# A change to a kernel

A Trainium2 kernel in raw Bass. Each change is traced through the code before it is run; then its result is given, and at the end why.

## The inputs

From the reference program:

~~~python
kernel_name = 'mk_xattn_seq_d2_seqx_r2_c9be3d'
~~~

The reference program's inputs, by name, type and shape:

~~~text
x: float32 [8, 100, 512]
ctx_1024: float32 [8, 722, 512]
L0_xattn_wq: float32 [512, 512]
L0_xattn_bq: float32 [512]
L0_xattn_wk: float32 [512, 512]
L0_xattn_bk: float32 [512]
L0_xattn_wv: float32 [512, 512]
L0_xattn_bv: float32 [512]
L0_xattn_wo: float32 [512, 512]
L0_xattn_bo: float32 [512]
L0_xattn_ln1_g: float32 [512]
L0_xattn_ln1_b: float32 [512]
L0_xattn_ln2_g: float32 [512]
L0_xattn_ln2_b: float32 [512]
L0_xattn_w1: float32 [512, 2048]
L0_xattn_b1: float32 [2048]
L0_xattn_w2: float32 [2048, 512]
L0_xattn_b2: float32 [512]
L1_xattn_Wq: float32 [512, 1024]
L1_xattn_Wk: float32 [512, 1024]
L1_xattn_Wv: float32 [512, 1024]
L1_xattn_Wfc: float32 [1024, 512]
L1_xattn_gamma: float32 [512]
L1_xattn_beta: float32 [512]
~~~

## The kernel

This version passes the check below. Parts that the changes do not touch are left out, as marked.

~~~python
import math
from contextlib import ExitStack
import concourse.bass as bass
from concourse import mybir
P = 128
B, SQ, SK, E = 8, 100, 722, 512
ROWS = B * SQ
ET = E // P
KT = -(-SK // P)
KROWS = [min(P, SK - P * t) for t in range(KT)]
# ... lines 11 to 17 stand in the diff
FT = FF // P
WS = 256.0
NCB = 4
HG = 4
# ... lines 22 to 27 left out
class Scope:
# ... lines 29 to 39 left out
    def ps(self, name, shape, dt=F32):
        return self.stack.enter_context(self.nc.psum_tensor(f"{self.name}_{name}", shape, dt))
    def sem(self, name):
        self.sems.append(self.nc.alloc_semaphore(f"{self.name}_{name}"))
# ... lines 44 to 62 left out
    def __init__(self, sc, jobs, rooms=()):
# ... lines 64 to 82 left out
def rows_stage(nc, name, ident16, res_d, w=None, lhs=(), res=None, bias=None, norm=None, keep=None, store=None, xT=None,
# ... lines 84 to 86 left out
    with Scope(nc, name) as sc:
# ... lines 88 to 209 left out
        def _(pool):
# ... lines 211 to 214 left out
            for i in range(-2, RT):
# ... lines 216 to 222 left out
                if T >= 0 and norm:
# ... lines 224 to 230 left out
                    pool.tensor_tensor(z[:r, T], z[:r, T], b_row[:r], ALU.add).then_inc(normed, 1)
        @blk.scalar
        def _(act):
            for T, r in enumerate(RROWS):
# ... lines 235 to 238 left out
                if xT is not None:
# ... lines 240 to 242 left out
                    act.copy(hi[:r, T % 3], z[:r, T]).then_inc(hi_made, 1)
# ... lines 244 to 246 left out
def mlp_up(nc, ident16, x_d, x1_d, xT, w_o, w_first, w, m_tiles, x1, b2_row, bias_col, scale, outT, vectors, b2_d, split, room, split_rooms):
    kt = xT.shape[2]
    late = range(EARLY, RT)
    with Scope(nc, "mlp_up") as sc:
# ... lines 251 to 255 left out
        f16_row = lambda i: flat[:, 12 * E + E * i:12 * E + E * (i + 1)]
        bo_row, g_row, b_row = (f32_row(i) for i in range(3))
        z = {T: f32_row(3 + i) for i, T in enumerate(late)}
# ... lines 259 to 265 stand in the diff
         rstd_made, centred, scaled, normed, part_hi_made, part_lo_made, turned, turn_copied) = (sc.sem(n) for n in (
             "power_set", "bo_loaded", "g_loaded", "b_loaded", "x1_loaded", "b2_loaded", "row_ready", "biased", "summed",
             "stats_made", "mv_made", "var_made", "rstd_made", "centred", "scaled", "normed", "part_hi_made", "part_lo_made",
             "turned", "turn_copied"))
        x_loaded = {T: sc.sem(f"x_loaded{T}") for T in late}
        blk = sc.block()
# ... lines 272 to 278 stand in the diff
            for T in late:
                sp.dma_start(x1[:RROWS[T], T], x_d[ROW0[T]:ROW0[T] + RROWS[T], :]).then_inc(x_loaded[T], 16)
            bo_d, g_d, b_d = vectors
            sp.dma_start(bo_row, bo_d.partition_broadcast(P)).then_inc(bo_loaded, 16)
# ... lines 283 to 285 left out
            sp.dma_start(x1[:, :EARLY], x1_d[:P * EARLY, :].rearrange("(t p) e -> p t e", p=P)).then_inc(x1_loaded, 16)
# ... lines 287 to 355 left out
        def _(dve):
            dve.memset(half_power[:], -0.5).then_inc(power_set, 1)
            for u, (m, n) in enumerate(uses):
                cols = slice(n * QHALF, (n + 1) * QHALF)
# ... lines 360 to 385 left out
        def _(pool):
            pool.wait_ge(power_set, 1)
            pool.wait_ge(bo_loaded, 16)
            for T in late:
                r = RROWS[T]
                pool.wait_ge(x_loaded[T], 16)
                pool.tensor_tensor(x1[:r, T], x1[:r, T], bo_row[:r], ALU.add).then_inc(biased, 1)
            pool.wait_ge(b_loaded, 16)
            for T in late:
# ... lines 395 to 398 left out
                pool.tensor_tensor(z[T][:r], z[T][:r], b_row[:r], ALU.add).then_inc(normed, 1)
class Slots:
    def __init__(self, layer):
        self.layer = layer
# ... lines 403 to 416 left out
        self.by_vector = (1, 5)
        self.out_hi_t, self.out_lo_t, self.out_t = (10, 12, 14) if layer == 0 else (7, 8, 9)
# ... lines 419 to 432 stand in the diff
        base = (s - self.units + 1) * self.n + j - ahead
# ... lines 434 to 445 stand in the diff
                T = self.row_tile(self.units - 1 if proj else self.units if scores else self.units + 1, j, self.row_turn)
                if T is not None:
                    uses.append(("row", T))
        return uses
    def kind(self, s):
        return (s // self.per + 1 < B if isinstance(s, int) else True, s < self.units, 1 <= s <= self.units, s >= 2)
    def misc_count(self, s, use):
        uses = [self.misc(*self.kind(q)) for q in range(s + 1)]
        if self.layer == 0:
            uses[0] = [("ctx", t) for t in range(KT)] + [("max", self.groups - 1)]
        return sum(len(u) for u in uses[:-1]) + uses[-1].index(use) + 1
def attention(nc, layer, ctx_d, ctxT_d, q_d, w_k, w_v, kb_col, vb_row, ident, ident16, eps, score_bias, outT,
              next_weights, queries, room=None, room_first=None, opening=None, closing=None):
    sl = Slots(layer)
    NG, NH, U = sl.groups, sl.heads, sl.units
    DK = 32 if layer == 0 else 64
    HPT = P // DK
    MR = 96 if layer == 0 else 64
    VC = 2 * DK + 1
    OC = VC if layer == 0 else DK + 1
# ... lines 466 to 472 left out
    with Scope(nc, f"attn{layer}") as sc:
# ... lines 474 to 501 left out
        late = sc.sb if layer == 0 else carve
        pv_sb = late("pv_sb", [P, 2, HG, OC])
        orecip = sc.sb("orecip", [P, 2, HG])
        o32 = late("o32", [P, E])
        oparts = late("oparts", [P, 2, E], F16)
# ... lines 507 to 510 left out
        if layer == 0:
            osum = sc.sb("osum", [P, HG, DK])
# ... lines 513 to 573 left out
        misc16 = misc32[:].bitcast(F16)
# ... lines 575 to 577 left out
        (proj_ready, proj_freed, k_hi_made, v_hi_made, max_ready, max_made, nm_hi_made, nm_made,
         misc_ready, misc_freed, sc_ready, exp_made, p_hi_made, pv_ready, pv_copied, recip_made,
         o_summed, o_normed, o_made, o_hi_made, o_lo_made) = (sc.sem(n) for n in (
             "proj_ready", "proj_freed", "k_hi_made", "v_hi_made", "max_ready", "max_made",
             "nm_hi_made", "nm_made", "misc_ready", "misc_freed", "sc_ready", "exp_made", "p_hi_made",
             "pv_ready", "pv_copied", "recip_made", "o_summed", "o_normed", "o_made",
             "o_hi_made", "o_lo_made"))
        p_lo_made = [sc.sem(f"p_lo_made{i}") for i in range(2)]
        stacked = [sc.sem(f"stacked{i}") for i in range(2)]
        q_loaded = [sc.sem(f"q_loaded{i}") for i in range(2)]
        ctxT_moved = [sc.sem(f"ctxT_moved{i}") for i in range(2)]
# ... lines 589 to 595 stand in the diff
            mid_loaded = [sc.sem(f"mid_loaded{T}") for T in range(EARLY)]
            mid_stored = [sc.sem(f"mid_stored{T}") for T in range(EARLY)]
            (bo_loaded, g2_loaded, b2_loaded, b1_loaded, mid_biased, mid_stats_made, mid_mv_made, mid_var_made,
             mid_rstd_made, mid_centred, mid_normed, mid_hi_made, mid_lo_made) = (sc.sem(n) for n in (
                 "bo_loaded", "g2_loaded", "b2_loaded", "b1_loaded", "mid_biased", "mid_stats_made",
                 "mid_mv_made", "mid_var_made", "mid_rstd_made", "mid_centred", "mid_normed", "mid_hi_made",
# ... lines 602 to 614 left out
        if layer == 0:
            c_loaded = [sc.sem(f"c_loaded{i}") for i in range(NCB)]
            c_hi_made, c_lo_made, k_lo_made = (sc.sem(n) for n in ("c_hi_made", "c_lo_made", "k_lo_made"))
# ... lines 618 to 648 left out
        def row_use(T):
            return NPROJ * (U - 1) + sl.row_place[T]
# ... lines 651 to 657 left out
        def lo_count(u, g, t):
            return (u * NG + g) * (KT // 2) + (t // 2 + 1)
        def prob_lo(eng, u, g, t):
            r = KROWS[t]
            eng.wait_ge(p_hi_made, (u * NG + g) * KT + (t + 1))
            eng.tensor_tensor(probs[:r, g % 2, 1, t, :HG * SQ], p32[:r, t % 3, :], probs[:r, g % 2, 0, t, :HG * SQ],
                              ALU.subtract).then_inc(p_lo_made[t % 2], 1)
# ... lines 665 to 668 left out
        def _(sp):
            def load_ctx_tile(b, t):
                n, r = ring(b, t), KROWS[t]
                if n is not None and n >= NCB:
                    used = n - NCB + (0 if n < 2 * NCB else KT - NCB if n < 3 * NCB else 2 * (KT - NCB)) + 1
                    sp.wait_ge(c_lo_made, used)
                    sp.wait_ge(stats_made, used)
                dst, sem, _count = context_tile(b, t)
                sp.dma_start(dst[:r], ctx_d[b, P * t:P * t + r, :]).then_inc(sem, 16)
# ... lines 678 to 697 left out
            def load_q(u, par, b):
# ... lines 699 to 703 left out
                else:
                    part = lambda a: q_d[a, h0:h0 + NH, :, bass.ds(b * SQ, SQ)].rearrange("h p r -> p h r")
# ... lines 706 to 712 left out
            def load_mid(T):
                sp.dma_start(mid[T], x_d[ROW0[T]:ROW0[T] + P, :]).then_inc(mid_loaded[T], 16)
            def store_mid(T):
                sp.wait_ge(proj_freed, row_use(T) + 1)
                sp.dma_start(x1_d[ROW0[T]:ROW0[T] + P, :], mid[T]).then_inc(mid_stored[T], 16)
# ... lines 718 to 733 left out
            def stack_k(u, par, i):
                if layer == 0:
                    sp.wait_ge(k_lo_made, 4 * u + 2 * i + 2)
                else:
                    sp.wait_ge(proj_freed, NPROJ * u + (4 * i + 4))
                tiles = slice(2 * i, 2 * i + 2)
                for j in range(HPT):
                    heads = slice(2 * HPT * i + j, 2 * HPT * (i + 1), HPT)
                    part = lambda a: knat[DK * j:DK * j + DK, tiles, a, :]
                    if layer == 0:
                        for row, a in enumerate((0, 1, 0)):
                            sp.dma_start(kstack[0][DK * row:DK * row + DK, par, heads, :], part(a)).then_inc(stacked[i], 16)
                    else:
                        sp.dma_start(kstack[0][:DK, par, heads, :], part(0)).then_inc(stacked[i], 16)
                        sp.dma_start(kstack[0][DK:, par, heads, :], part(1)).then_inc(stacked[i], 16)
                        sp.dma_start(kstack[1][:DK, par, heads, :], part(0)).then_inc(stacked[i], 16)
            def first_queries(tiles):
                sp.wait_ge(q_lo_made, 2 * tiles.stop)
                for j in range(HPT):
                    heads = slice(HPT * tiles.start + j, HPT * tiles.stop, HPT)
                    for row, a in enumerate((0, 0, 1)):
                        sp.dma_start(qstack[0][DK * row:DK * row + DK, 0, heads, :],
                                     qT[DK * j:DK * j + DK, a, tiles, 0, :SQ]).then_inc(q_first[tiles.start], 16)
# ... lines 757 to 763 left out
            if layer == 0:
                def unit(u, prep):
                    if u == U - 1:
                        sp.wait_ge(proj_ready, NPROJ * u)
                        sp.wait_ge(ctxT_moved[0], 16 * (B // 2))
                        load_mid(0)
                        sp.wait_ge(proj_freed, NPROJ * (u - 1) + 8)
                        sp.dma_start(bo_row, mid_vectors[0].partition_broadcast(P)).then_inc(bo_loaded, 16)
                        sp.dma_start(g2_row, mid_vectors[1].partition_broadcast(P)).then_inc(g2_loaded, 16)
                    load_q(u, u % 2, u)
                    if u == U - 1:
                        sp.dma_start(b2_row, mid_vectors[2].partition_broadcast(P)).then_inc(b2_loaded, 16)
                        load_mid(1)
                        sp.wait_ge(c_lo_made, KT * B)
                        sp.wait_ge(stats_made, KT * B)
# ... lines 779 to 785 stand in the diff
                    if u == U - 1:
                        store_mid(0)
                        sp.wait_ge(mid_stored[0], 16)
                        sp.wait_ge(mid_centred, 1)
                        load_mid(3)
# ... lines 791 to 800 stand in the diff
                    if prep:
                        store_rstd(u + 1)
                    if u + 2 < U:
                        load_ctx_tile(u + 2, 2)
                        load_ctx_tile(u + 2, 3)
                    if prep:
# ... lines 807 to 825 left out
                for t in range(NCB, KT):
                    load_ctx_tile(1, t)
                for i in range(2):
                    stack_k(0, 0, i)
                first_queries(slice(0, 1))
                first_queries(slice(1, 2))
                store_rstd(1)
                for t in range(NCB):
                    load_ctx_tile(2, t)
                load_rrow(1)
# ... lines 836 to 841 stand in the diff
                def unit(u, prep):
                    load_q(u, u % 2, u // 2)
# ... lines 844 to 849 left out
                    stack_k(u, u % 2, 0)
# ... lines 851 to 861 left out
            for u in range(1 - layer, U):
                unit(u, sl.kind(u)[0])
# ... lines 864 to 870 stand in the diff
                sp.wait_ge(b1_loaded, 16)
                for T in range(1, EARLY):
                    sp.wait_ge(mid_stored[T], 16)
# ... lines 874 to 887 left out
        def _(pe):
            def misc_wait(s, use, first=False):
                if not first:
                    pe.wait_ge(misc_freed, sl.misc_count(s, use) - 1)
            def ctx_transposes(b, t):
                r = KROWS[t]
                pe.wait_ge(c_lo_made, b * KT + (t + 1))
                misc_wait(b - 1, ("ctx", t), first=(b == 1 and t == 0))
# ... lines 896 to 930 left out
            def max_scores(u, par, g, hh):
                n_use = (u * NG + g) * HG + hh
# ... lines 933 to 936 left out
                elif hh == 0 and g == 0:
                    pe.wait_ge(q_loaded[par], 16 * NQ * (u // 2 if layer == 0 and par == 0 else u // 2 + 1))
                if h % (2 * HPT) == 0:
                    pe.wait_ge(stacked[h // (2 * HPT)], 16 * NSTACK * (u + 1))
                if n_use >= 1:
                    pe.wait_ge(max_made, n_use - 1 if closing_max(u, g) else n_use)
                if closing_max(u, g) and (g, hh) == (1, 1):
                    pe.wait_ge(proj_freed, row_use(EARLY - 1) + 1)
                kr = MR if layer == 0 else P
                for n in range(2):
                    last = pe.matmul(max_banks(u, g, hh)[:SQ, n, :HALF], qstack[0][:kr, par, h, :],
                                     kstack[0][:kr, par, h, n * HALF:(n + 1) * HALF], start=True, stop=True)
                last.then_inc(max_ready, 1)
            def max_transposes(s, G1, g):
                pe.wait_ge(nm_made, G1)
                misc_wait(s, ("max", g), first=(layer == 1 and s == 0))
                pe.transpose(misc16[:, :SQ], nmax_parts[:SQ, :], ident16[:SQ, :SQ]).then_inc(misc_ready, 1)
            def scores(s, u, par, g, t):
                n_use = (u * NG + g) * KT + t
                r = KROWS[t]
                if u == 0 and g == 1 and t == 0:
                    pe.wait_ge(onehot_placed[0], 16 * (NG - 1))
                if u == 1 and g == 0 and t == 0:
                    pe.wait_ge(onehot_placed[1], 16 * NG)
                if t == 0:
                    pe.wait_ge(misc_freed, sl.misc_count(s, ("max", g - 1)) if g else sl.misc_count(s - 1, ("max", NG - 1)))
# ... lines 963 to 975 left out
            def times_v(u, par, g, hh):
                G = u * NG + g
                if hh == 0:
                    for i in range(2):
                        pe.wait_ge(p_lo_made[i], (G + 1) * (KT // 2))
                    if g == 0:
                        pe.wait_ge(proj_freed, use(u, NPROJ - 1) + 1)
# ... lines 983 to 988 left out
                for t in range(KT):
                    r = KROWS[t]
                    v = vbuf[:r, par, t, h, :]
                    ph, pl = (probs[:r, g % 2, a, t, hh * SQ:hh * SQ + P] for a in range(2))
# ... lines 993 to 996 left out
                    else:
                        pe.matmul(p_pv[:, o:o + OC], ph, v[:, :OC], start=first, stop=False)
                        pe.matmul(p_pv[:, o:o + DK], ph, v[:, OC:], start=False, stop=False)
# ... lines 1000 to 1010 stand in the diff
            def row_products(T):
                r0, r = ROW0[T], RROWS[T]
# ... lines 1013 to 1018 stand in the diff
                    for i, (a, b) in enumerate(PARTS):
                        last = pe.matmul(p_proj[:r, row_use(T) % 2, :], outT[0][:, a, k, r0:r0 + r], next_weights[0][1 + b][:, k, :],
                                         start=(k + i == 0), stop=(k == ET - 1 and i == 2))
                last.then_inc(proj_ready, 1)
            def row_turn(s, T):
                r = RROWS[T]
                pe.wait_ge(mid_lo_made, T + 1)
                misc_wait(s, ("row", T))
# ... lines 1027 to 1030 left out
                last.then_inc(misc_ready, 1)
            def close_rows(T, half):
                r0, r = ROW0[T], RROWS[T]
                if T == 0 and half == 0:
                    pe.wait_ge(next_lo_made, ET * len(next_weights))
                    pe.wait_ge(proj_freed, NPROJ * U - 1)
                    pe.wait_ge(misc_freed, sl.misc_count(U - 1, ("out", 0)))
                if T == 1 and half == 0:
                    pe.wait_ge(proj_freed, NPROJ * U)
                if T == 2 and half == 0:
                    pe.wait_ge(max_made, U * NG * HG)
                if T >= 4 and half == 0:
                    pe.wait_ge(rows_summed, T - 3)
                if T == RT - 1:
                    pe.wait_ge(misc_freed, sl.misc_count(U + half, ("out", 0)))
                _src, w_hi, w_lo = next_weights[half]
                for k in range(ET):
                    for i, (a, b) in enumerate(PARTS):
                        last = pe.matmul(row_bank(T)[:r], outT[half][:, a, k, r0:r0 + r], (w_hi, w_lo)[b][:, k, :],
                                         start=(half == 0 and k + i == 0), stop=(half == 1 and k == ET - 1 and i == 2))
                if half == 1:
                    last.then_inc(rows_ready, 1)
# ... lines 1053 to 1059 stand in the diff
                if g == NG - 1 and proj and t == MAX_T:
                    max_transposes(s, s * NG + 1, g)
            def step(s, par, b, cpar, kind):
                prep, proj, has_scores, outs = kind
                for j in range(sl.n):
                    g, t = divmod(j, KT)
                    if g < NG - 1 and has_scores and t < HG:
                        max_scores(s - 1, 1 - par, g + 1, t)
                    if g == NG - 1 and proj and t < HG:
# ... lines 1069 to 1145 left out
            def turn(i):
# ... lines 1147 to 1150 left out
                src = cparts[:, i % 2] if i < KT else x_stage[:, (i - KT) % 2]
# ... lines 1152 to 1213 left out
        def _(act):
            def ctx_hi(b, t):
                r, n = KROWS[t], b * KT + t
                src, sem, count = context_tile(b, t)
# ... lines 1218 to 1240 left out
            def ctx_copy(b, t):
# ... lines 1242 to 1246 left out
                act.copy(ctxT[:, b % 2, :, :, P * t:P * t + r],
                         misc16.rearrange("p (a k s) -> p a k s", a=2, k=ET)[:, :, :, :r]).then_inc(misc_freed, 1)
            def k_hi(u, m):
                act.wait_ge(proj_freed, use(u, 2 * m + 1) + 1)
# ... lines 1251 to 1253 left out
            def evacuate(u, par, a):
                if a < 8 and layer == 0:
                    return
                if a < 8:
                    m, n = divmod(a, 2)
                    cols = slice(n * HALF, (n + 1) * HALF)
                    src = p_proj[:, a % 2, :HALF]
# ... lines 1261 to 1263 left out
                    act.activation(knat[:, m, 0, cols], src, ACT.Identity, scale=1.0 / WS).then_inc(k_hi_made, 1)
                else:
# ... lines 1266 to 1270 left out
                    if t == 0 and not (isinstance(u, int) and u < 2):
                        act.wait_ge(pv_ready, (u - 1) * NG)
                    act.activation(vbuf[:r, par, t, :, 0:DK], p_proj[:r, use(u, a) % 2, :].rearrange("p (h d) -> p h d", d=DK),
                                   ACT.Identity, scale=rstd[:r, par, t:t + 1] if layer == 0 else 1.0 / WS).then_inc(v_hi_made, 1)
            def out_hi(s):
                act.wait_ge(o_made, (s - 1) * NG)
# ... lines 1277 to 1282 stand in the diff
                if T >= 2:
                    act.wait_ge(misc_ready, sl.misc_count(U - 1 + (sl.row_base[T - 2] + sl.row_turn) // NSLOT, ("row", T - 2)))
                else:
                    act.wait_ge(misc_ready, sl.misc_count(U - 2, ("ctx", KT - 2 + T)))
                act.copy(cparts[:r, T % 2, 0, :], mid_z[T % 2][:r]).then_inc(mid_hi_made, 1)
            def row_copy(T):
                r0, r = ROW0[T], RROWS[T]
                act.wait_ge(misc_ready, sl.misc_count(U - 1 + (sl.row_base[T] + sl.row_turn) // NSLOT, ("row", T)))
                act.copy(outT[0][:, :, :, r0:r0 + r],
                         misc16.rearrange("p (a k s) -> p a k s", a=2, k=ET)[:, :, :, :r]).then_inc(misc_freed, 1)
            def step(s, par, b, cpar, kind):
                prep, proj, has_scores, outs = kind
                for j in range(sl.n):
                    g, t = divmod(j, KT)
                    if has_scores:
                        exp(s - 1, g, t)
                        if j > 0:
                            prob_hi(s - 1, *divmod(j - 1, KT))
                    if layer == 0 and prep:
                        if j in sl.c_hi:
                            ctx_hi(b + 1, sl.c_hi[j])
                        if j in sl.ctx and sl.ctx[j] not in sl.by_vector:
# ... lines 1305 to 1311 stand in the diff
                        act.wait_ge(next_loaded[ET * i + k], 16)
                        if i == 1:
# ... lines 1314 to 1329 left out
            def weight_hi(n, k):
                act.wait_ge(w_centred, ET * n + (k + 1))
                act.copy(weights[n][:, 0, k], wg[n % 2][:, k]).then_inc(w_hi_made, 1)
# ... lines 1333 to 1399 left out
        def _(dve):
            def ctx_stats(b, t):
                r = KROWS[t]
                src, sem, count = context_tile(b, t)
# ... lines 1404 to 1412 left out
            def ctx_lo(b, t):
                r, n = KROWS[t], b * KT + t
                src = context_tile(b, t)[0]
# ... lines 1416 to 1449 left out
            def place_max(s, use, par, g):
                dve.wait_ge(misc_ready, sl.misc_count(s, use))
                src = misc16[MR:MR + 2 * HG, :SQ].rearrange("p (o q) -> p o q", o=1).to_broadcast([2 * HG, HG, SQ])
                dve.tensor_copy(qstack[-1][MR:MR + 2 * HG, par, HG * g:HG * g + HG, :], src).then_inc(misc_freed, 1)
            def evacuate(u, par, a):
                if a < 8:
                    m, n = divmod(a, 2)
                    cols = slice(n * HALF, (n + 1) * HALF)
                    if layer == 0:
# ... lines 1459 to 1461 left out
                        if n == 0 and 4 * u + m >= 2:
                            dve.wait_ge(k_hi_made, 4 * u + (m - 1))
                            dve.wait_ge(k_lo_made, 4 * u + (m - 1))
                        dve.tensor_tensor(kscaled[:, m % 2, cols], p_proj[:, use(u, a) % 2, :HALF], rrow[:, par, cols],
                                          ALU.mult).then_inc(proj_freed, 1)
                    else:
                        dve.wait_ge(k_hi_made, 8 * u + (a + 1))
                        dve.scalar_tensor_tensor(knat[:, m, 1, cols], p_proj[:, a % 2, :HALF], 1.0 / WS, knat[:, m, 0, cols],
                                                 ALU.mult, ALU.subtract).then_inc(proj_freed, 1)
                else:
# ... lines 1472 to 1474 left out
                    dve.scalar_tensor_tensor(vbuf[:r, par, t, :, DK + 1:], p_proj[:r, use(u, a) % 2, :].rearrange("p (h d) -> p h d", d=DK),
                                             rstd[:r, par, t:t + 1] if layer == 0 else 1.0 / WS, vbuf[:r, par, t, :, 0:DK],
                                             ALU.mult, ALU.subtract).then_inc(proj_freed, 1)
            def copy_pv(u, g):
                G = u * NG + g
                dve.wait_ge(pv_ready, G + 1)
                if not (isinstance(u, int) and G < 2):
                    dve.wait_ge(o_normed if layer == 0 else o_made, G - 1)
# ... lines 1483 to 1488 stand in the diff
                out = outT[0 if layer == 0 else par]
# ... lines 1490 to 1495 stand in the diff
                dve.wait_ge(proj_freed, row_use(T) + 1)
                dve.bn_stats(stats[:r, T % 2, :], mid[T][:r]).then_inc(mid_stats_made, 1)
                dve.wait_ge(mid_stats_made, T + 1)
# ... lines 1499 to 1504 stand in the diff
                dve.scalar_tensor_tensor(mid_z[T % 2][:r], mid[T][:r], mv[:r, T, 0:1], g2_row[:r], ALU.subtract, ALU.mult).then_inc(mid_centred, 1)
            def row_final(T):
                z, r = mid_z[T % 2], RROWS[T]
                dve.wait_ge(mid_centred, T + 1)
                dve.wait_ge(mid_rstd_made, T + 1)
                dve.wait_ge(b2_loaded, 16)
                dve.scalar_tensor_tensor(z[:r], z[:r], mid_rstd[:r, T:T + 1], b2_row[:r], ALU.mult, ALU.add).then_inc(mid_normed, 1)
            def row_lo(T):
                r = RROWS[T]
                dve.wait_ge(mid_hi_made, T + 1)
                dve.tensor_tensor(cparts[:r, T % 2, 1, :], mid_z[T % 2][:r], cparts[:r, T % 2, 0, :], ALU.subtract).then_inc(mid_lo_made, 1)
            def sum_rows(T):
# ... lines 1517 to 1519 left out
                dve.scalar_tensor_tensor(res[T][:r], row_bank(T)[:r], 1.0 / WS, res[T][:r], ALU.mult, ALU.add).then_inc(rows_summed, 1)
# ... lines 1521 to 1525 left out
                dve.tensor_scalar(row_rstd[:r, T:T + 1], row_mv[:r, T, 1:2], last_eps, None, ALU.add).then_inc(row_var_made, 1)
                dve.wait_ge(g_loaded, 16)
                dve.scalar_tensor_tensor(res[T][:r], res[T][:r], row_mv[:r, T, 0:1], g_row[:r], ALU.subtract, ALU.mult).then_inc(rows_centred, 1)
            def finish_rows(T):
# ... lines 1530 to 1533 left out
                dve.scalar_tensor_tensor(res[T][:r], res[T][:r], row_rstd[:r, T:T + 1], b_row[:r], ALU.mult, ALU.add).then_inc(rows_made, 1)
            def step(s, par, b, cpar, kind):
                prep, proj, has_scores, outs = kind
                for j in range(sl.n):
# ... lines 1538 to 1550 left out
                    if layer == 0 and prep:
# ... lines 1552 to 1557 left out
                        if j == sl.row_t:
                            turn_rstd(s + 1)
                        if j in sl.ctx and sl.ctx[j] in sl.by_vector:
# ... lines 1561 to 1568 stand in the diff
                        if g < NG - 1 and has_scores:
                            place_max(s, ("max", g), 1 - par, g + 1)
                        if g == NG - 1 and proj:
                            place_max(s, ("max", g), par, 0)
                    if t == PV_T + HG - 1:
                        if g == 0 and outs:
                            copy_pv(s - 2, NG - 1)
                        if g > 0 and has_scores:
                            copy_pv(s - 1, g - 1)
                    if layer == 0 and (s, j) in sl.next_lo:
                        i, k = sl.next_lo[s, j]
                        dve.wait_ge(next_hi_made, ET * i + (k + 1))
                        dve.scalar_tensor_tensor(next_weights[i][2][:, k], next_stage(i, k), WS, next_weights[i][1][:, k],
                                                 ALU.mult, ALU.subtract).then_inc(next_lo_made, 1)
                    for i, k in next_tiles(s, j) if layer == 1 else ():
                        dve.wait_ge(next_hi_made, ET * i + (k + 1))
                        dve.scalar_tensor_tensor(next_weights[i][2][:, k], next_w32[i][:, k], WS, next_weights[i][1][:, k],
                                                 ALU.mult, ALU.subtract).then_inc(next_lo_made, 1)
# ... lines 1587 to 1592 stand in the diff
                        row_lo(sl.row_tile(s, j, sl.row_lo))
                    if sl.row_tile(s, j, sl.row_sum) is not None:
                        row_sum(sl.row_tile(s, j, sl.row_sum))
# ... lines 1596 to 1605 left out
                        finish_rows(RT - 3)
                        sum_rows(RT - 2)
                    if layer == 1 and s == U + 1 and j == sl.out_t + 1:
# ... lines 1609 to 1615 stand in the diff
                dve.wait_ge(q_made, u + 1)
                if layer == 1 and m >= RING:
                    dve.wait_ge(q_stored[m % RING], 16 * QPER * (m // RING))
# ... lines 1619 to 1621 left out
                dve.tensor_tensor(q_rows(1, m)[:, n], p32[:, u % 3, :], q_rows(0, m)[:, n], ALU.subtract).then_inc(q_lo_made, 1)
            def centre(n, k):
                dve.wait_ge(mean_ready, n + 1)
                dve.scalar_tensor_tensor(wg[n % 2][:, k], w32[n][:, k], g_scaled[:, k:k + 1], p_mean[n], ALU.mult, ALU.subtract).then_inc(w_centred, 1)
            def weight_lo(n, k):
                dve.wait_ge(w_hi_made, ET * n + (k + 1))
                dve.tensor_tensor(weights[n][:, 1, k], wg[n % 2][:, k], weights[n][:, 0, k], ALU.subtract).then_inc(w_lo_made, 1)
# ... lines 1629 to 1634 left out
            def x_lo(T):
                r = RROWS[T]
                dve.wait_ge(x_hi_made, T + 1)
                dve.scalar_tensor_tensor(x_stage[:r, T % 2, 1, :], x32[:r, T], x_rstd[:r, T:T + 1], x_stage[:r, T % 2, 0, :],
                                         ALU.mult, ALU.subtract).then_inc(x_lo_made, 1)
            dve.tensor_tensor(onehot[MR:MR + 2 * HG, :], ident[MR:MR + 2 * HG, MR:MR + HG],
                              ident[MR:MR + 2 * HG, MR + HG:MR + 2 * HG], ALU.add).then_inc(onehot_made, 1)
# ... lines 1642 to 1741 left out
        def _(pool):
# ... lines 1743 to 1750 left out
            def normalise(u, g):
                G = u * NG + g
                cols = slice(g * HG * DK, (g + 1) * HG * DK)
                out = o32[:SQ, cols].rearrange("p (h d) -> p h d", d=DK)
                recip = orecip[:SQ, g % 2, :].rearrange("p (h o) -> p h o", o=1).to_broadcast([SQ, HG, DK])
                pool.wait_ge(recip_made, G + 1)
                if g == 0 and not (isinstance(u, int) and u == 0):
                    pool.wait_ge(o_lo_made, u)
                if layer == 0:
                    pool.tensor_tensor(osum[:SQ], pv_sb[:SQ, g % 2, :, :DK], pv_sb[:SQ, g % 2, :, DK + 1:], ALU.add).then_inc(o_summed, 1)
                    pool.wait_ge(o_summed, G + 1)
                    pool.tensor_tensor(osum[:SQ], osum[:SQ], recip, ALU.mult).then_inc(o_normed, 1)
                    pool.wait_ge(o_normed, G + 1)
                    pool.tensor_tensor(o32[:SQ, cols], osum[:SQ].rearrange("p h d -> p (h d)"), vb_row[:SQ, cols], ALU.add).then_inc(o_made, 1)
                    pool.wait_ge(o_made, G + 1)
                else:
                    pool.tensor_tensor(out, pv_sb[:SQ, g % 2, :, :DK], recip, ALU.mult).then_inc(o_made, 1)
            def row_bias(T):
                pool.wait_ge(bo_loaded, 16)
                pool.wait_ge(mid_loaded[T], 16)
                pool.tensor_tensor(mid[T], mid[T], bo_row, ALU.add).then_inc(mid_biased, 1)
# ... lines 1772 to 1779 left out
            def out_lo(s):
                pool.wait_ge(o_hi_made, s - 1)
                pool.tensor_tensor(oparts[:SQ, 1, :], o32[:SQ, :], oparts[:SQ, 0, :], ALU.subtract).then_inc(o_lo_made, 1)
            def step(s, par, b, cpar, kind):
# ... lines 1784 to 1795 stand in the diff
                    if layer == 1 and t == PV_T + HG - 1:
                        if g == 0 and outs:
# ... lines 1798 to 1804 stand in the diff
                    if layer == 0 and s == U - 1 and j in sl.row_bias:
                        row_bias(sl.row_bias.index(j))
# ... lines 1807 to 1809 left out
                        row_rstds(4)
                    if layer == 1 and s == U + 1 and j == sl.out_t:
# ... lines 1812 to 1818 stand in the diff
                pool.tensor_scalar(dst, w32[n][:, 0], col[:, 0:1], None, ALU.mult).then_inc(pool_done, 1)
                for k in range(1, ET):
                    pool.wait_ge(pool_done, c + 2 * k - 1)
                    pool.tensor_scalar(pool_tmp, w32[n][:, k], col[:, k:k + 1], None, ALU.mult).then_inc(pool_done, 1)
                    pool.wait_ge(pool_done, c + 2 * k)
                    pool.tensor_tensor(dst, dst, pool_tmp, ALU.add).then_inc(sem if k == ET - 1 else pool_done, 1)
# ... lines 1825 to 1829 left out
            def ctx_lo(b, t):
# ... lines 1831 to 1833 left out
                pool.tensor_tensor(cparts[:r, t % 2, 1, :], context_tile(b, t)[0][:r], cparts[:r, t % 2, 0, :], ALU.subtract).then_inc(c_lo_made, 1)
            if layer == 0:
                done = [0]
                pool.wait_ge(vec_copied, 1)
                for k in range(ET):
                    pool.tensor_scalar(bias_spread[:, k, :], ones_mean[:], b_col[:, k:k + 1], float(E), ALU.mult, ALU.mult).then_inc(gain_spread, 1)
# ... lines 1840 to 1850 left out
def bass_two_cross_attentions(nc, x, ctx, wq, bq, wk, bk, wv, bv, wo, bo, ln1_g, ln1_b, ln2_g, ln2_b, w1, b1, w2, b2,
# ... lines 1852 to 1869 left out
    with Scope(nc, "kernel") as top:
# ... lines 1871 to 1878 left out
        with Scope(nc, "l0") as l0:
# ... lines 1880 to 1883 left out
            vb_row = l0.sb("vb_row", [P, E])
# ... lines 1885 to 1920 left out
def kernel(**inputs):
# ... lines 1922 to 1927 left out
    for name in _INS:
        a = _np.ascontiguousarray(inputs[name])
        arrays[f"in_{name}_dram"] = a
        args.append(nc.dram_tensor(f"in_{name}_dram", a.shape, _mybir.dt.from_np(a.dtype), kind="ExternalInput").ap())
    args.append(nc.dram_tensor("out_0_dram", (B, SQ, E), F32, kind="ExternalOutput").ap())
# ... lines 1933 to 1935 left out
~~~

## The check

Each version is built for the chip and then run in the instruction-level simulator with its race detector on. The run must end, and the outputs must be finite and agree with the reference within bounds. A version can fail by a data race, a semaphore race, a deadlock, NaN or inf, wrong values, a read of memory that it has not written, or a refusal by the build. The simulator fills memory that was never written with NaN and refuses most reads of bytes that still belong to an earlier tile.

## Change 1, to the kernel above

~~~diff
--- before.py
+++ after.py
@@ -11,7 +11,7 @@
 HALF = SK // 2
 ROW0, RROWS = [0, 128, 256, 384, 512, 640, 700], [128, 128, 128, 128, 128, 60, 100]
 RT = len(RROWS)
-EARLY = 4
+EARLY = 5
 QHALF = ROWS // 2
 H = 16
 FF = 4 * E
@@ -259,7 +259,7 @@
         parts = {T: (f16_row(2 * (i % 2)), f16_row(2 * (i % 2) + 1)) for i, T in enumerate(late)}
         weight_split = WeightSplit(sc, split, split_rooms)
         acc = sc.ps("acc", [P, 4, 512])
-        row_acc = sc.ps("row_acc", [P, 3, 512])
+        row_acc = sc.ps("row_acc", [P, 2, 512])
         tr = sc.ps("tr", [P, 2, ET, P], F16)
         acc_ready, made, hi_made, lo_made = (sc.sem(n) for n in ("acc_ready", "made", "hi_made", "lo_made"))
         (power_set, bo_loaded, g_loaded, b_loaded, x1_loaded, b2_loaded, row_ready, biased, summed, stats_made, mv_made, var_made,
@@ -272,7 +272,7 @@
         uses = [(m, n) for n in range(2) for m in range(m_tiles)]
         side = {0: 0, 2: 1, 6: 2, 10: 3, 14: 4, 18: 5, 22: 6}
         nth = lambda T: T - EARLY + 1
-        sum_at, norm_at, low_at, turn_at = ({u + 2 * i: T for i, T in enumerate(late)} for u in (4, 6, 8, 9))
+        sum_at, norm_at, low_at, turn_at = ({u + 2 * i: T for i, T in enumerate(late)} for u in (5, 7, 9, 12))
         @blk.sync
         def _(sp):
             weight_split.load(sp, 0)
@@ -419,14 +419,15 @@
         self.close = {i: divmod(i, 2) for i in range(10)} if layer == 1 else {}
         self.next = [4, 5, 10, 11]
         last = (B if layer == 0 else 2 * B) - 1
-        self.next_hi = {(last - 2, 20): (0, 0), (last - 2, 21): (0, 1), (last - 1, 20): (0, 2), (last - 1, 21): (0, 3),
+        self.next_hi = {(last - 2, 15): (0, 0), (last - 2, 16): (0, 1), (last - 1, 15): (0, 2), (last - 1, 16): (0, 3),
                         (last, 11): (1, 0), (last, 13): (1, 1), (last, 17): (1, 2), (last, 21): (1, 3)}
-        self.next_lo = {(last - 2, 22): (0, 0), (last - 2, 23): (0, 1), (last - 1, 22): (0, 2), (last - 1, 23): (0, 3),
+        self.next_lo = {(last - 2, 19): (0, 0), (last - 2, 20): (0, 1), (last - 1, 19): (0, 2), (last - 1, 20): (0, 3),
                         (last, 12): (1, 0), (last, 14): (1, 1), (last, 18): (1, 2), (last, 22): (1, 3)}
         self.row_bias = [3, 8, 13, 20]
-        self.row_base = [3, 9, 15, 21]
-        self.row_place = [4, 9, 13, 17]
-        self.row_acc, self.row_sum, self.row_pow, self.row_final, self.row_hi, self.row_lo, self.row_turn = 0, 2, 3, 4, 5, 7, 8
+        self.row_base = [3, 9, 15, 21, 45]
+        self.row_place = [4, 9, 13, 17, 18]
+        self.row_acc, self.row_sum, self.row_pow, self.row_centre, self.row_final, self.row_hi, self.row_lo, self.row_turn = 0, 2, 3, 3, 4, 5, 7, 8
+        self.shared_lo = {(last, g, t) for g in (2, 3) for t in (1, 3, 5)} if layer == 0 else set()
         self.units = B if layer == 0 else 2 * B
         self.per = self.units // B
     def row_tile(self, s, j, ahead):
@@ -434,12 +435,15 @@
         return self.row_base.index(base) if self.layer == 0 and base in self.row_base else None
     def misc(self, prep, proj, scores, outs):
         uses = []
+        layer0_end = self.layer == 0 and outs and not scores
         for j in range(self.n):
             g, t = divmod(j, KT)
             if prep and j in self.ctx:
                 uses.append(("ctx", self.ctx[j]))
+            if outs and j == self.out_t - 2 and layer0_end:
+                uses.append(("out", 0))
             if outs and j == self.out_t:
-                uses.append(("out", 0))
+                uses.append(("out", 1 if layer0_end else 0))
             if t == MAX_T and (scores if g < self.groups - 1 else proj):
                 uses.append(("max", g))
             if outs and not prep:
@@ -589,7 +593,7 @@
         if layer == 0:
             x1_d, mid_vectors, b1_d, b1_col = closing
             mid_room = [ctx_room[0][:, 2 * E * i:2 * E * (i + 1)].bitcast(F32) for i in range(5)]
-            mid = mid_room[:3] + mid_room[:1]
+            mid = mid_room[:3] + mid_room[:2]
             bo_row, g2_row, b2_row = rrow[:, 0, :E], mid_room[3], mid_room[4]
             mid_z = [c32[:, i, :] for i in range(2)]
             mid_rstd = sc.sb("mid_rstd", [P, EARLY])
@@ -779,7 +783,7 @@
                         load_next_tile(1, 0)
                         load_next_tile(1, 1)
                         load_mid(2)
-                    if prep:
+                    if prep and u > 1:
                         load_ctx_tile(u + 1, 4)
                         load_ctx_tile(u + 1, 5)
                     stack_k(u, u % 2, 0)
@@ -791,10 +795,11 @@
                         sp.wait_ge(k_lo_made, ET * U)
                         load_next_tile(1, 2)
                         load_next_tile(1, 3)
-                    stack_k(u, u % 2, 1)
                     if u in (U - 3, U - 2):
+                        sp.wait_ge(k_lo_made, ET * (u + 1))
                         load_next_tile(0, 2 * (u - U + 3))
                         load_next_tile(0, 2 * (u - U + 3) + 1)
+                    stack_k(u, u % 2, 1)
                     if u + 2 < U:
                         load_ctx_tile(u + 2, 0)
                         load_ctx_tile(u + 2, 1)
@@ -836,6 +841,8 @@
                 first_queries(slice(2, QM))
                 for m in range(QM):
                     store_queries(m)
+                for t in range(NCB, KT):
+                    load_ctx_tile(2, t)
                 queries_stored()
                 place_onehot([1])
             else:
@@ -864,7 +871,11 @@
             if layer == 0:
                 for i in range(2):
                     sp.wait_ge(ctxT_moved[i], 16 * (B // 2))
-                for T in range(1, EARLY - 1):
+                store_mid(1)
+                sp.wait_ge(mid_stored[1], 16)
+                sp.wait_ge(mid_centred, 2)
+                load_mid(4)
+                for T in range(2, EARLY - 1):
                     store_mid(T)
                 sp.dma_start(b1_col[:], b1_d.rearrange("(k p) -> p k", p=P), allow_slow_non_contiguous=True).then_inc(b1_loaded, 16)
                 store_mid(EARLY - 1)
@@ -1000,11 +1011,11 @@
                         last = pe.matmul(p_pv[:, o:o + OC], pl, v[:, :OC], start=False, stop=end)
                 if hh == HG - 1:
                     last.then_inc(pv_ready, 1)
-            def out_transposes(s):
-                pe.wait_ge(o_lo_made, s - 1)
-                misc_wait(s, ("out", 0))
+            def out_transposes(s, part=0, ks=range(ET)):
+                pe.wait_ge(o_lo_made, s - 1 + part)
+                misc_wait(s, ("out", part))
                 for a in range(2):
-                    for k in range(ET):
+                    for k in ks:
                         o = (a * ET + k) * P
                         last = pe.transpose(misc16[:, o:o + SQ], oparts[:SQ, a, k * P:(k + 1) * P], ident16[:SQ, :SQ])
                 last.then_inc(misc_ready, 1)
@@ -1013,6 +1024,8 @@
                 if T == 0:
                     pe.wait_ge(next_lo_made, ET)
                 pe.wait_ge(proj_freed, row_use(T) - 1)
+                if T == EARLY - 1:
+                    pe.wait_ge(max_made, U * NG * HG)
                 last_batch = (r0 + r - 1) // SQ
                 pe.wait_ge(misc_freed, sl.misc_count(last_batch + 2, ("out", 0)))
                 for k in range(ET):
@@ -1053,7 +1066,12 @@
             def turns(s, kind, j):
                 _prep, proj, has_scores, outs = kind
                 g, t = divmod(j, KT)
-                if outs and j == sl.out_t:
+                if layer == 0 and s == U + 1:
+                    if j == sl.out_t - 2:
+                        out_transposes(s, 0, range(ET - 1))
+                    if j == sl.out_t:
+                        out_transposes(s, 1, range(ET - 1, ET))
+                elif outs and j == sl.out_t:
                     out_transposes(s)
                 if g < NG - 1 and has_scores and t == MAX_T:
                     max_transposes(s, (s - 1) * NG + (g + 2), g)
@@ -1277,6 +1295,12 @@
                 if not (isinstance(s, int) and s == 2):
                     act.wait_ge(misc_ready, sl.misc_count(s - 1, ("out", 0)))
                 act.copy(oparts[:SQ, 0, :], o32[:SQ, :]).then_inc(o_hi_made, 1)
+            def last_out_hi(part):
+                if part == 0:
+                    act.wait_ge(misc_ready, sl.misc_count(U, ("out", 0)))
+                act.wait_ge(o_made, U * NG - 1 + part)
+                cols = (slice(0, E - P), slice(E - P, E))[part]
+                act.copy(oparts[:SQ, 0, cols], o32[:SQ, cols]).then_inc(o_hi_made, 1)
             def row_hi(T):
                 r = RROWS[T]
                 act.wait_ge(mid_normed, T + 1)
@@ -1305,7 +1329,10 @@
                             ctx_copy(b + 1, sl.ctx[j])
                     if layer == 0 and proj and j in sl.k_hi:
                         k_hi(s, sl.k_hi[j])
-                    if outs and j == sl.out_hi_t:
+                    if layer == 0 and s == U + 1:
+                        if j in (3, sl.out_hi_t):
+                            last_out_hi((3, sl.out_hi_t).index(j))
+                    elif outs and j == sl.out_hi_t:
                         out_hi(s)
                     if layer == 0 and (s, j) in sl.next_hi:
                         i, k = sl.next_hi[s, j]
@@ -1483,6 +1510,29 @@
                 dve.tensor_copy(pv_sb[:SQ, g % 2, :, :], p_pv[:SQ, :HG * OC].rearrange("p (h c) -> p h c", c=OC)).then_inc(pv_copied, 1)
                 dve.wait_ge(pv_copied, G + 1)
                 dve.reciprocal(orecip[:SQ, g % 2, :], pv_sb[:SQ, g % 2, :, DK]).then_inc(recip_made, 1)
+            def shared_prob_lo(u, g, t):
+                if (g, t) == (2, 1):
+                    dve.wait_ge(p_lo_made[1], lo_count(u, g - 1, KT - 1))
+                prob_lo(dve, u, g, t)
+            def last_normalise():
+                cols = slice(E - P, E)
+                recip = orecip[:SQ, 1, :].rearrange("p (h o) -> p h o", o=1).to_broadcast([SQ, HG, DK])
+                dve.wait_ge(o_made, U * NG - 1)
+                dve.wait_ge(recip_made, U * NG)
+                dve.tensor_tensor(osum[:SQ], pv_sb[:SQ, 1, :, :DK], pv_sb[:SQ, 1, :, DK + 1:], ALU.add).then_inc(o_summed, 1)
+                dve.wait_ge(o_summed, U * NG)
+                dve.tensor_tensor(osum[:SQ], osum[:SQ], recip, ALU.mult).then_inc(o_normed, 1)
+                dve.wait_ge(o_normed, U * NG)
+                dve.tensor_tensor(o32[:SQ, cols], osum[:SQ].rearrange("p h d -> p (h d)"), vb_row[:SQ, cols], ALU.add).then_inc(o_made, 1)
+            def last_out_lo(part):
+                cols = (slice(0, E - P), slice(E - P, E))[part]
+                dve.wait_ge(o_hi_made, U + part)
+                dve.tensor_tensor(oparts[:SQ, 1, cols], o32[:SQ, cols], oparts[:SQ, 0, cols], ALU.subtract).then_inc(o_lo_made, 1)
+            def last_out_copy(part):
+                ks = (slice(0, ET - 1), slice(ET - 1, ET))[part]
+                dve.wait_ge(misc_ready, sl.misc_count(U + 1, ("out", part)))
+                src = misc16.rearrange("p (a k s) -> p a k s", a=2, k=ET)[:, :, ks, :SQ]
+                dve.tensor_copy(outT[0][:, :, ks, (B - 1) * SQ:], src).then_inc(misc_freed, 1)
             def out_copy(s, par, b):
                 dve.wait_ge(misc_ready, sl.misc_count(s, ("out", 0)))
                 src = misc16.rearrange("p (a k s) -> p a k s", a=2, k=ET)[:, :, :, :SQ]
@@ -1490,6 +1540,10 @@
                 dve.tensor_copy(out[:, :, :, bass.ds(b * SQ, SQ)], src).then_inc(misc_freed, 1)
             def row_sum(T):
                 r = RROWS[T]
+                if T == EARLY - 1:
+                    dve.wait_ge(mid_biased, T)
+                    dve.wait_ge(mid_loaded[T], 16)
+                    dve.tensor_tensor(mid[T], mid[T], bo_row, ALU.add).then_inc(mid_biased, 1)
                 dve.wait_ge(proj_ready, row_use(T) + 1)
                 dve.wait_ge(mid_biased, T + 1)
                 dve.scalar_tensor_tensor(mid[T][:r], p_proj[:r, row_use(T) % 2, :], 1.0 / WS, mid[T][:r], ALU.mult, ALU.add).then_inc(proj_freed, 1)
@@ -1499,6 +1553,9 @@
                 dve.bn_aggr(mv[:r, T, :], stats[:r, T % 2, :]).then_inc(mid_mv_made, 1)
                 dve.wait_ge(mid_mv_made, T + 1)
                 dve.tensor_scalar(mid_rstd[:r, T:T + 1], mv[:r, T, 1:2], eps, None, ALU.add).then_inc(mid_var_made, 1)
+            def row_centre(T):
+                r = RROWS[T]
+                dve.wait_ge(mid_mv_made, T + 1)
                 dve.wait_ge(g2_loaded, 16)
                 if T >= 2:
                     dve.wait_ge(mid_lo_made, T - 1)
@@ -1561,8 +1618,20 @@
                             ctx_copy(s + 1, sl.ctx[j])
                     if layer == 0 and proj and j in sl.k_lo:
                         k_lo(s, sl.k_lo[j])
-                    if outs and j == sl.out_t:
+                    if layer == 0 and s == U + 1:
+                        if j == 6:
+                            last_out_lo(0)
+                        if j == 7:
+                            last_normalise()
+                        if j == sl.out_lo_t:
+                            last_out_copy(0)
+                            last_out_lo(1)
+                        if j == sl.out_t:
+                            last_out_copy(1)
+                    elif outs and j == sl.out_t:
                         out_copy(s, par, b - 2 if layer == 0 else b - 1)
+                    if has_scores and j > 0 and (s - 1, *divmod(j - 1, KT)) in sl.shared_lo:
+                        shared_prob_lo(s - 1, *divmod(j - 1, KT))
                     if layer == 1 and has_scores and j > 0 and (t - 1) % 2:
                         prob_lo(dve, s - 1, *divmod(j - 1, KT))
                     if t == MAX_T:
@@ -1587,6 +1656,8 @@
                     if proj:
                         for a in sl.evac[j]:
                             evacuate(s, par, a)
+                    if sl.row_tile(s, j, sl.row_centre) is not None:
+                        row_centre(sl.row_tile(s, j, sl.row_centre))
                     if sl.row_tile(s, j, sl.row_final) is not None:
                         row_final(sl.row_tile(s, j, sl.row_final))
                     if sl.row_tile(s, j, sl.row_lo) is not None:
@@ -1609,7 +1680,7 @@
                         finish_rows(RT - 2)
                         sum_rows(RT - 1)
                         finish_rows(RT - 1)
-                if layer == 1 and has_scores:
+                if has_scores and (layer == 1 or (s - 1, NG - 1, KT - 1) in sl.shared_lo):
                     prob_lo(dve, s - 1, NG - 1, KT - 1)
             def split_queries(u):
                 m, n = divmod(u, 2)
@@ -1784,12 +1855,12 @@
                 prep, proj, has_scores, outs = kind
                 for j in range(sl.n):
                     g, t = divmod(j, KT)
-                    if has_scores and j > 0 and (layer == 0 or (t - 1) % 2 == 0):
+                    if has_scores and j > 0 and (layer == 0 or (t - 1) % 2 == 0) and (s - 1, *divmod(j - 1, KT)) not in sl.shared_lo:
                         prob_lo(pool, s - 1, *divmod(j - 1, KT))
                     if layer == 0 and prep and j == sl.var_t:
                         ctx_rstd(s + 1)
                     if layer == 0 and t == PV_T:
-                        if g < 2 and outs:
+                        if g < 2 and outs and (s - 2, NG - 2 + g) != (U - 1, NG - 1):
                             normalise(s - 2, NG - 2 + g)
                         if g >= 2 and has_scores:
                             normalise(s - 1, g - 2)
@@ -1798,7 +1869,7 @@
                             normalise(s - 2, NG - 1)
                         if g > 0 and has_scores:
                             normalise(s - 1, g - 1)
-                    if outs and j == sl.out_lo_t:
+                    if outs and j == sl.out_lo_t and not (layer == 0 and s == U + 1):
                         out_lo(s)
                     if sl.row_tile(s, j, sl.row_pow) is not None:
                         row_power_of(sl.row_tile(s, j, sl.row_pow))
@@ -1812,7 +1883,7 @@
                         row_rstds(RT - 2)
                     if layer == 1 and s == U + 1 and j == sl.out_t + 1:
                         row_rstds(RT - 1)
-                if layer == 0 and has_scores:
+                if layer == 0 and has_scores and (s - 1, NG - 1, KT - 1) not in sl.shared_lo:
                     prob_lo(pool, s - 1, NG - 1, KT - 1)
             def column_sum(dst, n, col, sem, count):
                 c = done[0]
~~~

### Trace

1. Hunks in order.
 - `EARLY` 4 to 5.
 - `mlp_up`: `row_acc` drops to two banks; `sum_at` and its companions are retimed.
 - `Slots`: new `next_hi`/`next_lo` slots, a fifth `row_base` 45, a fifth `row_place` 18, `row_centre`, `shared_lo`.
 - `misc`: two "out" uses in layer 0's last step.
 - `mid` gets a fifth entry sharing `mid_room[1]`.
 - Sync queue: context tiles 4, 5 of batch 2 move to the prologue, `stack_k(…, 1)` moves after the next-weight loads, and `load_mid(4)` joins the tail.
 - PE: `out_transposes` split in parts; `row_products(4)` gains a `max_made` wait.
 - ACT: `last_out_hi`.
 - DVE: `shared_prob_lo`, `last_normalise`, `last_out_lo`, `last_out_copy`, the bias of row 4, `row_centre`.
 - Pool: the matching calls are removed.

2. `mlp_up`. With RT = 7, `late = range(EARLY, RT)` is T = 5, 6, so two `row_acc` banks match two tiles. `nth` is derived from `EARLY`. PSUM falls by one bank. The matmul lines that index the bank are left out, so nothing more can be read here.

3. Step lengths. Layer 0 has DK = 32, HPT = 4; with 16 heads and HG = 4, NG = 4, KT = 6, and the step has 24 slots j, U = B = 8. `row_tile` uses `base = (s - self.units + 1) * self.n + j - ahead`. For base 45: `row_acc` = 0 gives s = U, j = 21; `row_sum` = 2 gives s = U, j = 23; pow and centre give s = U+1, j = 0; final j = 1, hi j = 2, lo j = 4, turn j = 5. For T = 3 (base 21): acc is s = U-1, j = 21, and sum is s = U-1, j = 23. So the first four products all fall in step U-1 and the fifth falls late in step U.

4. Last output in halves. `o_hi_made` stands at 7 after the ordinary steps 2..8; `last_out_hi` makes 8 and 9. `last_out_lo(part)` waits `U + part` = 8, 9 and makes `o_lo_made` 8, 9. PE waits `s - 1 + part` = 8, 9 at s = 9. `o_made` is 31 after Pool's group 30; DVE waits 31 before touching `osum`, then makes 32. Columns 0..384 are groups 0..2 and 384..512 is group 3, so the ACT copy of part 0 reads finished bytes. Counts close.

5. Misc counts at s = U+1: row 4 at j = 5, "out" 0 at j = 12, "out" 1 at j = 14. PE issues them in that order, and `misc_wait` serialises each on `misc_freed`. One copy increments per use: `row_copy`, then two `last_out_copy`. Closed.

6. Shared `p_lo_made[1]`. Does a DVE increment mix with Pool's? At (2, 1) DVE waits `lo_count(u, 1, 5)` = (4u + 1)·3 + 3, which is all of Pool's odd increments so far; after that only DVE increments index 1 for u = 7. Pool skips the same tuples, including the tail (3, 5), which the DVE tail takes. Closed.

7. `mid[4]` shares `mid_room[1]` with `mid[1]`. The tail stores 1, waits `mid_stored[1]` and `mid_centred` 2, then loads. The last compute read of `mid[1]` is the centring counted by that 2. The DVE bias of row 4 waits `mid_biased` 4 and `mid_loaded[4]`; `bo_row` was waited on by Pool before its own `mid_biased` increments. The ordering closes.

8. The meaning of `EARLY - 1` elsewhere. An untouched line in `max_scores` reads `if closing_max(u, g) and (g, hh) == (1, 1):` then `pe.wait_ge(proj_freed, row_use(EARLY - 1) + 1)`. Formerly this meant row 3: summed at s = U-1, j = 23, before step U. With `EARLY` = 5 it means row 4. When does PE meet it, and who makes that count?

9. The definition of `closing_max` is left out, so its range is narrowed from printed counts. `evacuate` handles a < 8 for K and one a per context tile for V, so NPROJ = 8 + 6 = 14. Layer 1's `close_rows(1, 0)` waits `proj_freed, NPROJ * U`, the end of its projections. The old count, `NPROJ * (U - 1) + 17 + 1`, exceeds NPROJ·U, so it could never be met in layer 1; since the earlier version passes, the branch does not fire there. In layer 0 it counts the last unit's 14 projections plus four rows, so it can be met only around u = U-1. For u below U-1, the same wait would stop PE before it issued the projections counted. So if the branch fires at all, it fires for u = U-1, g = 1, hh = 1. The new `if T == EARLY - 1: pe.wait_ge(max_made, U * NG * HG)` agrees that closing maxima and row 4 contend for a projection bank.

10. PE order in layer 0. `step` issues `max_scores(s - 1, 1 - par, g + 1, t)` for g < NG-1 and t < HG. With s = U, j = 1 (g = 0, t = 1) this is `max_scores(U - 1, ·, 1, 1)`. There PE waits for `proj_freed` ≥ 7·14 + 18 + 1 = 117.

11. Who reaches 117? The last projection and rows 0..3 give `row_use(3) + 1` = 98 + 18 = 116. The 117th increment is `row_sum(4)` on DVE, `.then_inc(proj_freed, 1)`, after `dve.wait_ge(proj_ready, row_use(T) + 1)`. That `proj_ready` comes from PE's `row_products(4)` at s = U, j = 21, which is behind the blocked j = 1 on the same in-order PE stream. Layer 0's V and K evacuations are already all spent, so no other increment exists.

12. There is a second side of the same cycle: `row_products(4)` itself waits `max_made` = 128, every maximum of unit U-1, including those of groups 1 to 3 that come after the blocked one. The two waits contradict each other in any placement of the product: row 4 after all maxima, and maximum (1, 1) after row 4. A different issue order would not free it.

13. Remaining places. `stack_k(…, 1)` now follows a wait `k_lo_made, ET * (u + 1)` = 4u + 4, and its own `k_lo_made` wait for i = 1 is also 4u + 4, so no extra delay arises. The early load of batch 2 tiles 4 and 5 depends on ring lines partly left out; no verdict is taken from it.

14. Weighing: the split output and shared low parts close by their counts. The closing-maximum wait retargeted by `EARLY` = 5 asks for an increment that depends on the waiting PE, on every schedule. The forecast is that PE stops at step U, j = 1 of layer 0, DVE stops at `row_sum(4)` if not sooner, and the run ends in deadlock.

Verdict before the run: it deadlocks (chance of passing: 4 in 100).

### Result

The version deadlocked.

~~~text
DeadlockException: Deadlock detected!
simulate(): machine quiescent with 35 timeline(s) still parked — deadlock:
  core 0 I-10172: parked on SemWait { wait: SyncWait { sync_type: semaphore, id: 186, ant_name: Some("attn0_p_hi_made"), wait_mode: sem_ge_imm, wait_value: Some(169), wait_reg: None }, receive_overhead_ns: 35 }
  core 0 I-5710: parked on SemWait { wait: SyncWait { sync_type: semaphore, id: 175, ant_name: Some("attn0_proj_freed"), wait_mode: sem_ge_imm, wait_value: Some(117), wait_reg: None }, receive_overhead_ns: 29 }
[cut]
~~~

## Trying a fix

Steps 10 to 12 found this: `attn0_proj_freed` parked at 117 is `row_use(EARLY - 1) + 1`. `store_mid(4)` asks 117 too; the cut message names no engine. `attn0_p_hi_made` at 169, unit 7's first, is downstream. The wait needs row 3's count, 116.

~~~diff
--- before.py
+++ after.py
@@ -953,5 +953,5 @@
                     pe.wait_ge(max_made, n_use - 1 if closing_max(u, g) else n_use)
                 if closing_max(u, g) and (g, hh) == (1, 1):
-                    pe.wait_ge(proj_freed, row_use(EARLY - 1) + 1)
+                    pe.wait_ge(proj_freed, row_use(EARLY - 2) + 1)
                 kr = MR if layer == 0 else P
                 for n in range(2):
~~~

At 116 the wait is met by `row_sum(3)` in step U-1, as before the change. The increment to 117 is ordered after the wait, since `row_products(4)` follows on the same queue and still waits for all 128 maxima. The remaining risk is a second fault in code the deadlock kept from running: row 4's tail, the split last output, the shared low parts, or the `row_acc` index in `mlp_up`, whose lines are left out. Chance of passing: 84 in 100.

The patched version passed the check.

The run confirms that the guard in `max_scores` closed the cycle: with 116 in place of 117 the version passes. The patched version was not run on a chip. The patch cures the fault, adds no order and gives up no part of the change; `store_mid(4)` rightly keeps its wait. No hunk was tested alone.

## Why change 1 failed

A wait must not need an increment that is issued later on its own in-order queue, or that depends on work issued later there; the code decides this. Before the change, `EARLY - 1` named row 3, summed in step U-1, ahead of the closing maxima. The Trainium skill's page "Debugging Trainium Hangs" lists unsatisfiable semaphore waits as a hang cause, so a chip would hang too (not run).

The trace in hindsight. Steps 8 to 12 decided the case, and the message bears out the value they computed. Step 9 inferred where `closing_max` holds, its definition being left out. The parked wait alone does not settle that, since `store_mid(4)` on the sync queue asks for the same count; the patched version changes only the guard in `max_scores` and passes, which settles that the branch fires in layer 0. Step 2 left the `row_acc` indexing open and step 13 the ring loads; the patched version keeps both changes, and the check raised nothing there.

To carry over. When a constant such as the number of early rows grows, recompute every untouched wait that derives a count from it, and check that the increment it now names is not issued later on the waiting engine's own queue, nor dependent on work issued later there.
